# A change to a kernel

A Trainium2 kernel in Tile. Each change is traced through the code before it is run; then its result is given, and at the end why.

## The inputs

From the reference program:

~~~python
kernel_name = 'mk_adaln_ffn_d1_seqx_r4_8bed85'
~~~

The reference program's inputs, by name, type and shape:

~~~text
x: float32 [64, 64, 1024]
cond_128: float32 [64, 128]
fside_S_0: float32 [64]
L0_cond_weight: float32 [64, 16, 9]
L0_cond_c_weight: float32 [64, 128]
L0_ffn_gate: float32 [8, 16]
L0_ffn_kernel: float32 [1024, 1024]
L0_ffn_bias: float32 [1024]
L0_ffn_lora_A: float32 [16, 32, 1024]
L0_ffn_lora_B: float32 [16, 1024, 32]
L0_ffn_lora_A_shared: float32 [32, 1024]
L0_ffn_lora_B_shared: float32 [1024, 32]
~~~

## The kernel

This version passes the check below.

~~~python
from contextlib import ExitStack
import concourse.bass as bass
import concourse.tile as tile
from concourse import mybir
from concourse.masks import make_identity
from concourse._compat import with_exitstack
F32 = mybir.dt.float32
F32R = mybir.dt.float32r
ALU = mybir.AluOpType
PSUM = bass.MemoryType.PSUM
P = 128
NS, C, L = 64, 64, 1024
G, CG, OG, KW = 4, 16, 16, 9
D = 1024
NB, NL, R = 8, 16, 32
NT = NS // 2
BT = NT // NB
JB = 129
CH = ((0, 352), (352, 320), (672, 352))
CA = 1
DS = 3 * R
NBIAS = 2
AW = 8 * R
@with_exitstack
def adaln_ffn(ctx: ExitStack, tc: tile.TileContext, xt, x, tw, w0, w1, w2, la, lb, gt,
              las, lbs, cw, ct, fs, bias, out):
    nc = tc.nc
    wsrc = (w0, w1, w2)
    const = ctx.enter_context(tc.tile_pool(name="const", bufs=1))
    pcv = ctx.enter_context(tc.tile_pool(name="pcv", bufs=2, space=PSUM))
    pmm = ctx.enter_context(tc.tile_pool(name="pmm", bufs=5, space=PSUM))
    pax = ctx.enter_context(tc.tile_pool(name="pax", bufs=1, space=PSUM))
    raw = ctx.enter_context(tc.tile_pool(name="raw", bufs=4))
    dram = ctx.enter_context(tc.tile_pool(name="dram", bufs=2, space=bass.MemoryType.DRAM))
    work = ctx.enter_context(tc.tile_pool(name="work", bufs=2))
    def f32(t):
        return t.bitcast(F32)
    def hi_of(dst, src):
        nc.scalar.copy(dst, src)
    def lo_of(dst, src, hi, eng=None):
        (eng or nc.vector).tensor_tensor(dst, src, f32(hi), ALU.subtract)
    xin, xsp = {}, {}
    def load(i, parts=1):
        t = work.tile([P, G, 2, JB], F32, tag="xt", name=f"xt{i}", bufs=2)
        xin[i] = t
        n = G // parts
        return [lambda g=g: nc.sync.dma_start(t[:, g:g + n], xt[i][:, g:g + n]) for g in range(0, G, n)]
    def split(i, parts=1):
        t = xin.pop(i)
        h = work.tile([P, G, 2, JB], F32R, tag="xh", name=f"xh{i}", bufs=2)
        l = work.tile([P, G, 2, JB], F32R, tag="xl", name=f"xl{i}", bufs=2)
        n = G // parts
        xsp[i] = (h, l)
        def part(g):
            s = slice(g, g + n)
            hi_of(h[:, s], t[:, s])
            lo_of(l[:, s], t[:, s], h[:, s])
        return [lambda g=g: part(g) for g in range(0, G, n)]
    twr = work.tile([P, 2, G, P], F32, tag="v", name="twr", bufs=1)
    cwt = const.tile([P, G, P], F32, name="cwt")
    ctt = const.tile([P, NS], F32, name="ctt")
    fst = const.tile([P, G], F32, name="fst")
    gat = const.tile([P, NL, NB], F32, name="gat")
    x0 = load(0, 2)
    nc.sync.dma_start(twr[:, :, 0:2], tw[:, :, 0:2])
    x0[0]()
    nc.scalar.dma_start(ctt, ct)
    nc.scalar.dma_start(cwt, cw)
    nc.scalar.dma_start(fst, fs)
    nc.sync.dma_start(twr[:, :, 2:4], tw[:, :, 2:4])
    x0[1]()
    sar = work.tile([DS, D], F32, tag="xr", name="sar", bufs=2)
    sbr = work.tile([DS, D], F32, tag="xr", name="sbr", bufs=2)
    nc.scalar.dma_start(sar, las)
    nc.scalar.dma_start(sbr, lbs)
    nc.scalar.dma_start(gat, gt)
    th = const.tile([P, 2, G, P], F32R, name="th")
    tl = const.tile([P, 2, G, P], F32R, name="tl")
    s0 = split(0, 2)
    for n, g in enumerate((0, 2)):
        s = (slice(None), slice(None), slice(g, g + 2))
        hi_of(th[s], twr[s])
        lo_of(tl[s], twr[s], th[s])
        s0[n]()
    cadd = const.tile([P, G, NS], F32, name="cadd")
    pc = pmm.tile([P, G, NS], F32, tag="mm", name="pc")
    def context():
        for g in range(G):
            nc.tensor.matmul(pc[:, g, :], cwt[:, g, :], ctt, start=True, stop=True)
        nc.vector.tensor_tensor(cadd, pc, fst.unsqueeze(2).to_broadcast([P, G, NS]), ALU.add)
    ysp = {}
    def conv(i, parts=1):
        h, l = xsp.pop(i)
        v = work.tile([P, G, 2, P], F32, tag="v", name=f"v{i}", bufs=1)
        z = work.tile([P, 8, P], F32, tag="z", name=f"z{i}", bufs=1)
        for hf in range(2):
            ps = pcv.tile([P, 2, 2, P], F32, tag="cv", name=f"cv{i}_{hf}")
            for gg in range(2):
                g = 2 * hf + gg
                prods = [(kt, a, b) for kt in range(2) for a, b in ((th, h), (tl, h), (th, l))]
                for n, (kt, a, b) in enumerate(prods):
                    nc.tensor.matmul(ps[:, gg], a[:, kt, g, :], b[:, g, :, kt:kt + P],
                                     start=(n == 0), stop=(n == len(prods) - 1))
            if i == 0 and hf == 0:
                context()
            g0 = 2 * hf
            c = cadd[:, g0:g0 + 2, 2 * i:2 * i + 2]
            nc.vector.tensor_tensor(v[:, g0:g0 + 2], ps, c.unsqueeze(3).to_broadcast([P, 2, 2, P]), ALU.add)
            nc.vector.transpose(
                z[:, :, hf * 64:hf * 64 + 64].rearrange("p k (m o) -> p m k o", o=OG),
                v[:, g0:g0 + 2].rearrange("p g n j -> p (g n j)"))
        yh = work.tile([P, 8, P], F32R, tag="yh", name=f"yh{i}", bufs=2)
        yl = work.tile([P, 8, P], F32R, tag="yl", name=f"yl{i}", bufs=2)
        n = P // parts
        for m in range(0, P, n):
            s = (slice(None), slice(None), slice(m, m + n))
            hi_of(yh[s], z[s])
            lo_of(yl[s], z[s], yh[s])
        ysp[i] = (yh, yl)
    sa = work.tile([DS, 8, P], F32R, tag="ot", name="sa", bufs=2)
    sb = work.tile([DS, D], F32R, tag="ot", name="sb", bufs=2)
    def shared():
        for dst, src, q in ((sa.rearrange("r k p -> r (k p)"), sar, 2), (sb, sbr, 1)):
            hi_of(dst, src)
            rows = slice(q * R, q * R + R)
            lo_of(dst[rows, :], src[rows, :], dst[rows, :], nc.vector)
    wh = [const.tile([P, 8, 352], F32R, name=f"wh{c}") for c in range(3)]
    wl = [const.tile([P, 8, 352], F32R, name=f"wl{c}") for c in range(3)]
    wst = {}
    def wload(c):
        for k0 in range(0, 8, 2):
            wr = raw.tile([P, 2, CH[c][1]], F32, tag="st", name=f"wr{c}_{k0}")
            nc.sync.dma_start(wr, wsrc[c][:, k0:k0 + 2, :])
            wst[c, k0] = wr
    def fold(c, pool=()):
        c0, n = CH[c]
        for k0 in range(0, 8, 2):
            wr = wst.pop((c, k0))
            for k in (k0, k0 + 1):
                ps = pcv.tile([P, n], F32, tag="cv", name=f"pf{c}_{k}")
                nc.tensor.matmul(ps, sa[:, k, :], sb[:, c0:c0 + n], start=True, stop=True)
                nc.vector.tensor_tensor(wr[:, k - k0, :], wr[:, k - k0, :], ps, ALU.add)
            h, l = wh[c][:, k0:k0 + 2, :n], wl[c][:, k0:k0 + 2, :n]
            hi_of(h, wr)
            lo_of(l, wr, h, nc.gpsimd if k0 in pool else None)
    lora = const.tile([P, NL, 2, AW], F32, name="lora")
    def lload(w, n0, n):
        src = (la, lb)[w]
        nc.sync.dma_start(lora[:, n0:n0 + n, w, :], src[:, n0:n0 + n, :])
    bst = [const.tile([DS + NBIAS, D], F32R, name=f"bst{n}") for n in range(2)]
    eff = {}
    def mix(b, part, n, eng):
        s = (slice(None), part)
        if n == 0:
            if b not in eff:
                eff[b] = work.tile([P, 2, AW], F32, tag="eff", name=f"eff{b}", bufs=2)
            eng.tensor_scalar(eff[b][s], lora[:, 0][s], gat[:, 0, b:b + 1], None, ALU.mult)
        else:
            eng.scalar_tensor_tensor(eff[b][s], lora[:, n][s], gat[:, n, b:b + 1], eff[b][s],
                                     ALU.mult, ALU.add)
    def put_a(b):
        e = eff[b][:, 0].rearrange("p (k r) -> p k r", r=R)
        h = wh[CA][:, :, 320:352]
        hi_of(h, e)
        lo_of(wl[CA][:, :, 320:352], e, h)
    def put_b(b):
        t = work.tile([P, 2, AW], F32R, tag="bhl", name=f"bhl{b}", bufs=1)
        hi_of(t[:, 0], eff[b][:, 1])
        lo_of(t[:, 1], eff[b][:, 1], t[:, 0])
        sc = dram.tile([P, 2, AW], F32, tag="bsc", name=f"bsc{b}")
        nc.sync.dma_start(sc, f32(t))
        for q, part in enumerate((0, 1, 0)):
            nc.sync.dma_start(
                f32(bst[b % 2][q * R:q * R + R, :]).rearrange("r (c d) -> r c d", d=AW),
                sc[:, part].rearrange("(c r) d -> r c d", r=R))
    axt = [const.tile([DS + NBIAS, P], F32R, name=f"axt{n}") for n in range(2)]
    ident = const.tile([P, P], F32, name="ident")
    acc, axs, xrs, ots = {}, {}, {}, {}
    def residual(i):
        xrs[i] = work.tile([P, D], F32, tag="xr", name=f"xr{i}", bufs=2)
        nc.sync.dma_start(xrs[i], x[i * P:(i + 1) * P, :])
    def turn(i):
        pt = pax.tile([DS, P], F32, tag="ax", name=f"pt{i}")
        nc.tensor.transpose(pt, axs.pop(i).rearrange("p a r -> p (a r)"), ident)
        at = axt[i % 2]
        hi_of(at[0:DS, :], pt)
        lo_of(at[2 * R:3 * R, :], pt[2 * R:3 * R, :], at[2 * R:3 * R, :])
    def product(i, c, between=None):
        yh, yl = ysp[i]
        n = CH[c][1]
        m = n + R if c == CA else n
        ps = pmm.tile([P, 352], F32, tag="mm", name=f"mm{i}_{c}")
        acc[i, c] = ps
        for k in range(8):
            for q, (a, b) in enumerate(((yh, wh), (yh, wl), (yl, wh))):
                nc.tensor.matmul(ps[:, :m], a[:, k, :], b[c][:, k, :m],
                                 start=(k == 0 and q == 0), stop=(k == 7 and q == 2))
            if k == 3 and between:
                between()
        if c == CA:
            t = work.tile([P, 3, R], F32, tag="axs", name=f"axs{i}")
            nc.scalar.copy(t, ps[:, 320:352].unsqueeze(1).to_broadcast([P, 3, R]))
            axs[i] = t
    def finish(i, c):
        c0, n = CH[c]
        if i not in ots:
            ots[i] = work.tile([P, D], F32, tag="ot", name=f"ot{i}", bufs=2)
        ot, ps = ots[i], acc.pop((i, c))
        nc.tensor.matmul(ps[:, :n], axt[i % 2], bst[(i // BT) % 2][:, c0:c0 + n],
                         start=False, stop=True, skip_group_check=True)
        nc.vector.tensor_tensor(ot[:, c0:c0 + n], ps[:, :n], xrs[i][:, c0:c0 + n], ALU.add)
    def store(i, c0=0, n=D):
        nc.sync.dma_start(out[i * P:(i + 1) * P, c0:c0 + n], ots[i][:, c0:c0 + n])
    shared()
    wload(0)
    for f in load(1):
        f()
    lload(0, 0, 8)
    wload(2)
    lload(0, 8, 8)
    wload(1)
    lload(1, 0, 8)
    lload(1, 8, 8)
    bia = const.tile([P, 8], F32, name="bia")
    bih = const.tile([P, NBIAS, 8], F32R, name="bih")
    nc.scalar.dma_start(bia, bias)
    conv(0, 2)
    fold(0, pool=(2, 6))
    split(1)[0]()
    conv(1)
    product(0, 0)
    fold(2, pool=(0, 4))
    make_identity(nc, ident)
    for n in range(NL):
        mix(0, 0, n, nc.vector)
    product(1, 0)
    product(0, 2)
    hi_of(bih[:, 0, :], bia)
    lo_of(bih[:, 1, :], bia, bih[:, 0, :])
    for t in bst:
        for n in range(NBIAS):
            nc.sync.dma_start(f32(t[DS + n:DS + n + 1, :]).rearrange("o (p d) -> o p d", p=P), f32(bih[:, n, :]))
    for t in axt:
        nc.vector.memset(f32(t[DS:DS + NBIAS, :]), 1.0)
    residual(0)
    residual(1)
    fold(1)
    put_a(0)
    for n in range(NL):
        mix(0, 1, n, nc.vector)
    put_b(0)
    product(1, 2)
    product(0, 1)
    for f in load(2):
        f()
    split(2)[0]()
    conv(2)
    turn(0)
    product(1, 1)
    for c in range(3):
        finish(0, c)
    store(0)
    turn(1)
    both = slice(0, 2)
    for i in range(2, NT):
        if i + 1 < NT:
            for f in load(i + 1):
                f()
            split(i + 1)[0]()
            conv(i + 1)
        if i == 2:
            for c in range(3):
                finish(1, c)
            store(1)
        b = i // BT
        if i % BT == 0:
            put_a(b)
        if i % BT == 2 and b + 1 < NB:
            for n in range(NL):
                mix(b + 1, both, n, nc.vector)
            put_b(b + 1)
        residual(i)
        product(i, 1)
        product(i, 0, lambda: turn(i))
        finish(i, 1)
        finish(i, 0)
        product(i, 2)
        finish(i, 2)
        store(i)
def kernel(x, cond_128, fside_S_0, L0_cond_weight, L0_cond_c_weight, L0_ffn_gate, L0_ffn_kernel,
           L0_ffn_bias, L0_ffn_lora_A, L0_ffn_lora_B, L0_ffn_lora_A_shared, L0_ffn_lora_B_shared):
    import numpy as np
    import concourse.bacc as bacc
    from concourse.bass_utils import run_bass_kernel_spmd
    f = np.float32
    x, cond, fside, w, c_w, gate, kern, bias, lo_a, lo_b, sh_a, sh_b = (
        np.asarray(a) for a in (
            x, cond_128, fside_S_0, L0_cond_weight, L0_cond_c_weight, L0_ffn_gate, L0_ffn_kernel,
            L0_ffn_bias, L0_ffn_lora_A, L0_ffn_lora_B, L0_ffn_lora_A_shared, L0_ffn_lora_B_shared))
    xp = np.zeros((NS, C, 8 * JB), f)
    xp[:, :, 4:4 + L] = x
    xt = xp.reshape(NT, 2, G, CG, JB, 8).transpose(0, 5, 3, 2, 1, 4).reshape(NT, P, G, 2, JB)
    tw = np.zeros((8, CG, 2, G, 8, OG), f)
    wg = w.reshape(G, OG, CG, KW)
    for kt in range(2):
        for ti in range(8):
            for to in range(8):
                k = 8 * kt + ti - to
                if 0 <= k < KW:
                    tw[ti, :, kt, :, to, :] = wg[:, :, :, k].transpose(2, 0, 1)
    tw = tw.reshape(P, 2, G, P)
    wk = kern.reshape(4, 32, 4, 2, D).transpose(2, 1, 0, 3, 4).reshape(P, 8, D)
    ws = [wk[:, :, c0:c0 + n] for c0, n in CH]
    la = lo_a.reshape(NL, R, 4, 32, 4, 2).transpose(4, 3, 0, 2, 5, 1).reshape(P, NL, AW)
    lb = lo_b.reshape(NL, 4, AW, R).transpose(1, 3, 0, 2).reshape(P, NL, AW)
    gt = np.broadcast_to(gate.T.reshape(1, NL, NB), (P, NL, NB))
    las = sh_a.reshape(R, 4, 32, 4, 2).transpose(0, 1, 4, 3, 2).reshape(R, D)
    las = np.concatenate([las] * 3)
    lbs = np.concatenate([sh_b.T] * 3)
    cw = np.broadcast_to(c_w.T.reshape(P, G, 1, OG), (P, G, 8, OG)).reshape(P, G, P)
    fs = np.broadcast_to(fside.reshape(G, 1, OG), (G, 8, OG)).reshape(G, P).T
    xr = x.reshape(NT, 2, G, OG, L).transpose(0, 2, 1, 3, 4).reshape(NS * C, L)
    given = [xt, xr, tw, *ws, la, lb, gt, las, lbs, cw, cond.T, fs, bias.reshape(P, 8)]
    nc = bacc.Bacc("TRN2", target_bir_lowering=False, num_devices=1)
    arrays, args = {}, []
    for n, a in enumerate(given):
        a = np.ascontiguousarray(a)
        arrays[f"in_{n}_dram"] = a
        args.append(nc.dram_tensor(f"in_{n}_dram", a.shape, mybir.dt.from_np(a.dtype), kind="ExternalInput").ap())
    args.append(nc.dram_tensor("out_0_dram", (NS * C, D), F32, kind="ExternalOutput").ap())
    with tile.TileContext(nc) as tc:
        adaln_ffn(tc, *args)
    r = run_bass_kernel_spmd(nc, [arrays], core_ids=[0])
    return np.ascontiguousarray(
        r.results[0]["out_0_dram"].reshape(NT, G, 2, OG, L).transpose(0, 2, 1, 3, 4)).reshape(NS, C, L)
~~~

## The check

Each version is built for the chip and then run in the instruction-level simulator with its race detector on. The run must end, and the outputs must be finite and agree with the reference within bounds. A version can fail by a data race, a semaphore race, a deadlock, NaN or inf, wrong values, a read of memory that it has not written, or a refusal by the build. The simulator fills memory that was never written with NaN and refuses most reads of bytes that still belong to an earlier tile. Tile gives a tile its slot at its first write; tiles of one tag take their slots in the order in which the code first writes them, while other ready work may be reordered; a deadlock over slots is found when the kernel is built. The race detector takes semaphore waits and drains, with what follows from them, as order. Queue order serves between TensorE's matmuls and transposes, except in the row-tile case below; on another engine it does not order a compute instruction's write after an earlier compute instruction's read, whatever the distance. It also counts as data races, when nothing orders them, two engines on one PSUM bank and 32-partition quadrant, reads included; two matmuls from different row tiles of one tiling mode into one bank and quadrant; and two Pool instructions in which different Q7 cores both read or both write the same 16 partitions, the cores being counted from each operand's start partition. A wait on an engine's compute instruction covers its earlier compute instructions. Most reads of SBUF or PSUM bytes last written under another tensor's name are refused, padding included.

## Change 1, to the kernel above

~~~diff
--- before.py
+++ after.py
@@ -20,6 +20,8 @@
 CA = 1
 DS = 3 * R
 NBIAS = 2
+E = mybir.EngineType
+ORDERED = (E.PE, E.DVE, E.Activation, E.Pool, E.SP)
 AW = 8 * R
 @with_exitstack
 def adaln_ffn(ctx: ExitStack, tc: tile.TileContext, xt, x, tw, w0, w1, w2, la, lb, gt,
@@ -40,90 +42,58 @@
     def lo_of(dst, src, hi, eng=None):
         (eng or nc.vector).tensor_tensor(dst, src, f32(hi), ALU.subtract)
     xin, xsp = {}, {}
-    def load(i, parts=1):
-        t = work.tile([P, G, 2, JB], F32, tag="xt", name=f"xt{i}", bufs=2)
-        xin[i] = t
-        n = G // parts
-        return [lambda g=g: nc.sync.dma_start(t[:, g:g + n], xt[i][:, g:g + n]) for g in range(0, G, n)]
-    def split(i, parts=1):
-        t = xin.pop(i)
-        h = work.tile([P, G, 2, JB], F32R, tag="xh", name=f"xh{i}", bufs=2)
-        l = work.tile([P, G, 2, JB], F32R, tag="xl", name=f"xl{i}", bufs=2)
-        n = G // parts
-        xsp[i] = (h, l)
-        def part(g):
-            s = slice(g, g + n)
-            hi_of(h[:, s], t[:, s])
-            lo_of(l[:, s], t[:, s], h[:, s])
-        return [lambda g=g: part(g) for g in range(0, G, n)]
-    twr = work.tile([P, 2, G, P], F32, tag="v", name="twr", bufs=1)
-    cwt = const.tile([P, G, P], F32, name="cwt")
-    ctt = const.tile([P, NS], F32, name="ctt")
-    fst = const.tile([P, G], F32, name="fst")
-    gat = const.tile([P, NL, NB], F32, name="gat")
-    x0 = load(0, 2)
-    nc.sync.dma_start(twr[:, :, 0:2], tw[:, :, 0:2])
-    x0[0]()
-    nc.scalar.dma_start(ctt, ct)
-    nc.scalar.dma_start(cwt, cw)
-    nc.scalar.dma_start(fst, fs)
-    nc.sync.dma_start(twr[:, :, 2:4], tw[:, :, 2:4])
-    x0[1]()
-    sar = work.tile([DS, D], F32, tag="xr", name="sar", bufs=2)
-    sbr = work.tile([DS, D], F32, tag="xr", name="sbr", bufs=2)
-    nc.scalar.dma_start(sar, las)
-    nc.scalar.dma_start(sbr, lbs)
-    nc.scalar.dma_start(gat, gt)
+    def load(i, g=0, n=G):
+        if i not in xin:
+            xin[i] = work.tile([P, G, 2, JB], F32, tag="xt", name=f"xt{i}", bufs=2)
+        nc.sync.dma_start(xin[i][:, g:g + n], xt[i][:, g:g + n])
+    def split(i, g=0, n=G, eng=None):
+        if i not in xsp:
+            xsp[i] = [work.tile([P, G, 2, JB], F32R, tag=t, name=f"{t}{i}", bufs=2) for t in ("xh", "xl")]
+        t, (h, l) = xin[i], xsp[i]
+        s = slice(g, g + n)
+        hi_of(h[:, s], t[:, s])
+        lo_of(l[:, s], t[:, s], h[:, s], eng)
     th = const.tile([P, 2, G, P], F32R, name="th")
     tl = const.tile([P, 2, G, P], F32R, name="tl")
-    s0 = split(0, 2)
-    for n, g in enumerate((0, 2)):
-        s = (slice(None), slice(None), slice(g, g + 2))
-        hi_of(th[s], twr[s])
-        lo_of(tl[s], twr[s], th[s])
-        s0[n]()
     cadd = const.tile([P, G, NS], F32, name="cadd")
-    pc = pmm.tile([P, G, NS], F32, tag="mm", name="pc")
-    def context():
-        for g in range(G):
-            nc.tensor.matmul(pc[:, g, :], cwt[:, g, :], ctt, start=True, stop=True)
-        nc.vector.tensor_tensor(cadd, pc, fst.unsqueeze(2).to_broadcast([P, G, NS]), ALU.add)
-    ysp = {}
-    def conv(i, parts=1):
-        h, l = xsp.pop(i)
-        v = work.tile([P, G, 2, P], F32, tag="v", name=f"v{i}", bufs=1)
-        z = work.tile([P, 8, P], F32, tag="z", name=f"z{i}", bufs=1)
-        for hf in range(2):
-            ps = pcv.tile([P, 2, 2, P], F32, tag="cv", name=f"cv{i}_{hf}")
-            for gg in range(2):
-                g = 2 * hf + gg
-                prods = [(kt, a, b) for kt in range(2) for a, b in ((th, h), (tl, h), (th, l))]
-                for n, (kt, a, b) in enumerate(prods):
-                    nc.tensor.matmul(ps[:, gg], a[:, kt, g, :], b[:, g, :, kt:kt + P],
-                                     start=(n == 0), stop=(n == len(prods) - 1))
-            if i == 0 and hf == 0:
-                context()
-            g0 = 2 * hf
-            c = cadd[:, g0:g0 + 2, 2 * i:2 * i + 2]
-            nc.vector.tensor_tensor(v[:, g0:g0 + 2], ps, c.unsqueeze(3).to_broadcast([P, 2, 2, P]), ALU.add)
-            nc.vector.transpose(
-                z[:, :, hf * 64:hf * 64 + 64].rearrange("p k (m o) -> p m k o", o=OG),
-                v[:, g0:g0 + 2].rearrange("p g n j -> p (g n j)"))
-        yh = work.tile([P, 8, P], F32R, tag="yh", name=f"yh{i}", bufs=2)
-        yl = work.tile([P, 8, P], F32R, tag="yl", name=f"yl{i}", bufs=2)
-        n = P // parts
-        for m in range(0, P, n):
-            s = (slice(None), slice(None), slice(m, m + n))
-            hi_of(yh[s], z[s])
-            lo_of(yl[s], z[s], yh[s])
-        ysp[i] = (yh, yl)
+    cps, zs, ysp = {}, {}, {}
+    def conv(i, hf):
+        h, l = xsp[i]
+        ps = pcv.tile([P, 2, 2, P], F32, tag="cv", name=f"cv{i}_{hf}")
+        cps[i, hf] = ps
+        for gg in range(2):
+            g = 2 * hf + gg
+            prods = [(kt, a, b) for a, b in ((th, h), (tl, h), (th, l)) for kt in range(2)]
+            for n, (kt, a, b) in enumerate(prods):
+                nc.tensor.matmul(ps[:, gg], a[:, kt, g, :], b[:, g, :, kt:kt + P],
+                                 start=(n == 0), stop=(n == len(prods) - 1))
+    def turned(i, hf):
+        if hf == 0:
+            zs[i] = (work.tile([P, G, 2, P], F32, tag="v", name=f"v{i}", bufs=1),
+                     work.tile([P, 8, P], F32, tag="z", name=f"z{i}", bufs=1))
+        v, z = zs[i]
+        g0 = 2 * hf
+        c = cadd[:, g0:g0 + 2, 2 * i:2 * i + 2]
+        nc.vector.tensor_tensor(v[:, g0:g0 + 2], cps.pop((i, hf)),
+                                c.unsqueeze(3).to_broadcast([P, 2, 2, P]), ALU.add)
+        nc.vector.transpose(
+            z[:, :, hf * 64:hf * 64 + 64].rearrange("p k (m o) -> p m k o", o=OG),
+            v[:, g0:g0 + 2].rearrange("p g n j -> p (g n j)"))
+    def halves(i, m=0, n=P):
+        if i not in ysp:
+            ysp[i] = [work.tile([P, 8, P], F32R, tag=t, name=f"{t}{i}", bufs=2) for t in ("yh", "yl")]
+        yh, yl = ysp[i]
+        z = zs[i][1][:, :, m:m + n]
+        hi_of(yh[:, :, m:m + n], z)
+        lo_of(yl[:, :, m:m + n], z, yh[:, :, m:m + n])
+    sar = work.tile([DS, 8, P], F32, tag="xr", name="sar", bufs=2)
+    sbr = work.tile([DS, D], F32, tag="xr", name="sbr", bufs=2)
     sa = work.tile([DS, 8, P], F32R, tag="ot", name="sa", bufs=2)
     sb = work.tile([DS, D], F32R, tag="ot", name="sb", bufs=2)
-    def shared():
-        for dst, src, q in ((sa.rearrange("r k p -> r (k p)"), sar, 2), (sb, sbr, 1)):
-            hi_of(dst, src)
-            rows = slice(q * R, q * R + R)
-            lo_of(dst[rows, :], src[rows, :], dst[rows, :], nc.vector)
+    def shared(dst, src, q):
+        hi_of(dst, src)
+        rows = slice(q * R, q * R + R)
+        lo_of(dst[rows], src[rows], dst[rows], nc.gpsimd)
     wh = [const.tile([P, 8, 352], F32R, name=f"wh{c}") for c in range(3)]
     wl = [const.tile([P, 8, 352], F32R, name=f"wl{c}") for c in range(3)]
     wst = {}
@@ -132,32 +102,32 @@
             wr = raw.tile([P, 2, CH[c][1]], F32, tag="st", name=f"wr{c}_{k0}")
             nc.sync.dma_start(wr, wsrc[c][:, k0:k0 + 2, :])
             wst[c, k0] = wr
-    def fold(c, pool=()):
+    def fold(c, k0, eng=None):
         c0, n = CH[c]
-        for k0 in range(0, 8, 2):
-            wr = wst.pop((c, k0))
-            for k in (k0, k0 + 1):
-                ps = pcv.tile([P, n], F32, tag="cv", name=f"pf{c}_{k}")
-                nc.tensor.matmul(ps, sa[:, k, :], sb[:, c0:c0 + n], start=True, stop=True)
-                nc.vector.tensor_tensor(wr[:, k - k0, :], wr[:, k - k0, :], ps, ALU.add)
-            h, l = wh[c][:, k0:k0 + 2, :n], wl[c][:, k0:k0 + 2, :n]
-            hi_of(h, wr)
-            lo_of(l, wr, h, nc.gpsimd if k0 in pool else None)
+        wr = wst.pop((c, k0))
+        for k in (k0, k0 + 1):
+            ps = pcv.tile([P, n], F32, tag="cv", name=f"pf{c}_{k}")
+            nc.tensor.matmul(ps, sa[:, k, :], sb[:, c0:c0 + n], start=True, stop=True)
+            nc.vector.tensor_tensor(wr[:, k - k0, :], wr[:, k - k0, :], ps, ALU.add)
+        h, l = wh[c][:, k0:k0 + 2, :n], wl[c][:, k0:k0 + 2, :n]
+        hi_of(h, wr)
+        lo_of(l, wr, h, eng)
     lora = const.tile([P, NL, 2, AW], F32, name="lora")
+    gat = const.tile([P, NL, NB], F32, name="gat")
     def lload(w, n0, n):
-        src = (la, lb)[w]
-        nc.sync.dma_start(lora[:, n0:n0 + n, w, :], src[:, n0:n0 + n, :])
+        nc.sync.dma_start(lora[:, n0:n0 + n, w, :], (la, lb)[w][:, n0:n0 + n, :])
     bst = [const.tile([DS + NBIAS, D], F32R, name=f"bst{n}") for n in range(2)]
     eff = {}
-    def mix(b, part, n, eng):
+    def mix(b, part, ns):
         s = (slice(None), part)
-        if n == 0:
-            if b not in eff:
-                eff[b] = work.tile([P, 2, AW], F32, tag="eff", name=f"eff{b}", bufs=2)
-            eng.tensor_scalar(eff[b][s], lora[:, 0][s], gat[:, 0, b:b + 1], None, ALU.mult)
-        else:
-            eng.scalar_tensor_tensor(eff[b][s], lora[:, n][s], gat[:, n, b:b + 1], eff[b][s],
-                                     ALU.mult, ALU.add)
+        if b not in eff:
+            eff[b] = work.tile([P, 2, AW], F32, tag="eff", name=f"eff{b}", bufs=2)
+        for n in ns:
+            if n == 0:
+                nc.vector.tensor_scalar(eff[b][s], lora[:, 0][s], gat[:, 0, b:b + 1], None, ALU.mult)
+            else:
+                nc.vector.scalar_tensor_tensor(eff[b][s], lora[:, n][s], gat[:, n, b:b + 1], eff[b][s],
+                                               ALU.mult, ALU.add)
     def put_a(b):
         e = eff[b][:, 0].rearrange("p (k r) -> p k r", r=R)
         h = wh[CA][:, :, 320:352]
@@ -179,28 +149,26 @@
     def residual(i):
         xrs[i] = work.tile([P, D], F32, tag="xr", name=f"xr{i}", bufs=2)
         nc.sync.dma_start(xrs[i], x[i * P:(i + 1) * P, :])
+    def product(i, c, ks=range(8)):
+        yh, yl = ysp[i]
+        n = CH[c][1]
+        m = n + R if c == CA else n
+        if ks[0] == 0:
+            acc[i, c] = pmm.tile([P, 352], F32, tag="mm", name=f"mm{i}_{c}")
+        ps = acc[i, c]
+        for k in ks:
+            for q, (a, b) in enumerate(((yh, wh), (yh, wl), (yl, wh))):
+                nc.tensor.matmul(ps[:, :m], a[:, k, :], b[c][:, k, :m],
+                                 start=(k == 0 and q == 0), stop=(k == 7 and q == 2))
+    def lora_out(i):
+        axs[i] = work.tile([P, 3, R], F32, tag="axs", name=f"axs{i}")
+        nc.scalar.copy(axs[i], acc[i, CA][:, 320:352].unsqueeze(1).to_broadcast([P, 3, R]))
     def turn(i):
         pt = pax.tile([DS, P], F32, tag="ax", name=f"pt{i}")
         nc.tensor.transpose(pt, axs.pop(i).rearrange("p a r -> p (a r)"), ident)
         at = axt[i % 2]
         hi_of(at[0:DS, :], pt)
         lo_of(at[2 * R:3 * R, :], pt[2 * R:3 * R, :], at[2 * R:3 * R, :])
-    def product(i, c, between=None):
-        yh, yl = ysp[i]
-        n = CH[c][1]
-        m = n + R if c == CA else n
-        ps = pmm.tile([P, 352], F32, tag="mm", name=f"mm{i}_{c}")
-        acc[i, c] = ps
-        for k in range(8):
-            for q, (a, b) in enumerate(((yh, wh), (yh, wl), (yl, wh))):
-                nc.tensor.matmul(ps[:, :m], a[:, k, :], b[c][:, k, :m],
-                                 start=(k == 0 and q == 0), stop=(k == 7 and q == 2))
-            if k == 3 and between:
-                between()
-        if c == CA:
-            t = work.tile([P, 3, R], F32, tag="axs", name=f"axs{i}")
-            nc.scalar.copy(t, ps[:, 320:352].unsqueeze(1).to_broadcast([P, 3, R]))
-            axs[i] = t
     def finish(i, c):
         c0, n = CH[c]
         if i not in ots:
@@ -211,82 +179,157 @@
         nc.vector.tensor_tensor(ot[:, c0:c0 + n], ps[:, :n], xrs[i][:, c0:c0 + n], ALU.add)
     def store(i, c0=0, n=D):
         nc.sync.dma_start(out[i * P:(i + 1) * P, c0:c0 + n], ots[i][:, c0:c0 + n])
-    shared()
+    twr = work.tile([P, 2, G, P], F32, tag="v", name="twr", bufs=1)
+    cwt = const.tile([P, G, P], F32, name="cwt")
+    ctt = const.tile([P, NS], F32, name="ctt")
+    fst = const.tile([P, G], F32, name="fst")
+    bia = const.tile([P, 8], F32, name="bia")
+    bih = const.tile([P, NBIAS, 8], F32R, name="bih")
+    for g in (0, 2):
+        nc.scalar.dma_start(twr[:, :, g:g + 2], tw[:, :, g:g + 2])
+        load(0, g, 2)
+    nc.gpsimd.dma_start(ctt, ct)
+    nc.gpsimd.dma_start(cwt, cw)
+    nc.gpsimd.dma_start(fst, fs)
+    nc.gpsimd.dma_start(gat, gt)
+    nc.gpsimd.dma_start(bia, bias)
+    for t in axt:
+        nc.gpsimd.memset(f32(t[DS:DS + NBIAS, :]), 1.0)
+    make_identity(nc, ident)
+    nc.sync.dma_start(sar, las)
+    nc.sync.dma_start(sbr, lbs)
+    load(1)
     wload(0)
-    for f in load(1):
-        f()
+    wload(2)
     lload(0, 0, 8)
-    wload(2)
     lload(0, 8, 8)
     wload(1)
+    load(2)
     lload(1, 0, 8)
     lload(1, 8, 8)
-    bia = const.tile([P, 8], F32, name="bia")
-    bih = const.tile([P, NBIAS, 8], F32R, name="bih")
-    nc.scalar.dma_start(bia, bias)
-    conv(0, 2)
-    fold(0, pool=(2, 6))
-    split(1)[0]()
-    conv(1)
-    product(0, 0)
-    fold(2, pool=(0, 4))
-    make_identity(nc, ident)
-    for n in range(NL):
-        mix(0, 0, n, nc.vector)
-    product(1, 0)
-    product(0, 2)
+    residual(0)
+    for g in (0, 2):
+        s = (slice(None), slice(None), slice(g, g + 2))
+        hi_of(th[s], twr[s])
+        lo_of(tl[s], twr[s], th[s])
+        split(0, g, 2)
+    conv(0, 0)
+    pc = pmm.tile([P, G, NS], F32, tag="mm", name="pc")
+    for g in range(G):
+        nc.tensor.matmul(pc[:, g, :], cwt[:, g, :], ctt, start=True, stop=True)
+    nc.vector.tensor_tensor(cadd, pc, fst.unsqueeze(2).to_broadcast([P, G, NS]), ALU.add)
+    shared(sa, sar, 2)
+    shared(sb, sbr, 1)
+    conv(0, 1)
+    turned(0, 0)
+    turned(0, 1)
+    split(1, 0, 2)
+    halves(0, 0, 64)
+    halves(0, 64, 64)
+    split(1, 2, 2)
+    conv(1, 0)
+    turned(1, 0)
+    fold(0, 0, nc.gpsimd)
+    conv(1, 1)
+    turned(1, 1)
+    product(0, 0, range(0, 2))
+    fold(0, 2, nc.gpsimd)
+    product(0, 0, range(2, 4))
+    halves(1)
+    fold(0, 4, nc.gpsimd)
+    product(0, 0, range(4, 6))
+    fold(0, 6, nc.gpsimd)
+    product(0, 0, range(6, 8))
+    fold(2, 0, nc.gpsimd)
+    product(1, 0, range(0, 3))
+    fold(2, 2, nc.gpsimd)
+    product(1, 0, range(3, 6))
+    fold(2, 4, nc.gpsimd)
+    product(1, 0, range(6, 8))
+    product(0, 2, range(0, 3))
+    fold(2, 6, nc.gpsimd)
+    product(0, 2, range(3, 8))
+    mix(0, 0, range(0, 8))
+    fold(1, 0, nc.gpsimd)
+    product(1, 2, range(0, 2))
+    fold(1, 2, nc.gpsimd)
+    product(1, 2, range(2, 4))
+    mix(0, 0, range(8, 16))
+    fold(1, 4)
+    product(1, 2, range(4, 6))
+    put_a(0)
+    fold(1, 6)
+    product(1, 2, range(6, 8))
+    split(2)
     hi_of(bih[:, 0, :], bia)
     lo_of(bih[:, 1, :], bia, bih[:, 0, :])
     for t in bst:
         for n in range(NBIAS):
             nc.sync.dma_start(f32(t[DS + n:DS + n + 1, :]).rearrange("o (p d) -> o p d", p=P), f32(bih[:, n, :]))
-    for t in axt:
-        nc.vector.memset(f32(t[DS:DS + NBIAS, :]), 1.0)
-    residual(0)
+    product(0, 1)
+    lora_out(0)
+    mix(0, 1, range(0, 16))
+    put_b(0)
     residual(1)
-    fold(1)
-    put_a(0)
-    for n in range(NL):
-        mix(0, 1, n, nc.vector)
-    put_b(0)
-    product(1, 2)
-    product(0, 1)
-    for f in load(2):
-        f()
-    split(2)[0]()
-    conv(2)
+    conv(2, 0)
     turn(0)
-    product(1, 1)
+    conv(2, 1)
     for c in range(3):
         finish(0, c)
     store(0)
+    turned(2, 0)
+    turned(2, 1)
+    product(1, 1)
+    lora_out(1)
+    load(3)
+    halves(2)
     turn(1)
+    split(3)
     both = slice(0, 2)
+    done = {}
     for i in range(2, NT):
+        b = i // BT
+        if i + 2 < NT:
+            load(i + 2)
+        residual(i)
         if i + 1 < NT:
-            for f in load(i + 1):
-                f()
-            split(i + 1)[0]()
-            conv(i + 1)
+            conv(i + 1, 0)
+            conv(i + 1, 1)
         if i == 2:
             for c in range(3):
                 finish(1, c)
             store(1)
-        b = i // BT
+        if i + 1 < NT:
+            turned(i + 1, 0)
+            turned(i + 1, 1)
+            halves(i + 1)
         if i % BT == 0:
             put_a(b)
-        if i % BT == 2 and b + 1 < NB:
-            for n in range(NL):
-                mix(b + 1, both, n, nc.vector)
-            put_b(b + 1)
-        residual(i)
+        if i + 2 < NT:
+            split(i + 2)
         product(i, 1)
-        product(i, 0, lambda: turn(i))
+        lora_out(i)
+        product(i, 0, range(0, 4))
+        turn(i)
+        product(i, 0, range(4, 8))
         finish(i, 1)
         finish(i, 0)
+        if b + 1 < NB:
+            n0, n1 = done.get(b, 0), NL * (i % BT + 1) // BT
+            mix(b + 1, both, range(n0, n1))
+            done[b] = n1
+            if n1 == NL:
+                put_b(b + 1)
         product(i, 2)
         finish(i, 2)
         store(i)
+    last = {}
+    nosync = mybir.DependencyInfo(mybir.DependencyClass.NoSync, mybir.DependencyReason.DATA)
+    for ins in list(nc.cur_bb.bb.instructions):
+        if ins.engine in ORDERED:
+            if ins.engine in last:
+                tc.add_manual_dep(ins, last[ins.engine].name, nosync, reason="issue order")
+            last[ins.engine] = ins
 def kernel(x, cond_128, fside_S_0, L0_cond_weight, L0_cond_c_weight, L0_ffn_gate, L0_ffn_kernel,
            L0_ffn_bias, L0_ffn_lora_A, L0_ffn_lora_B, L0_ffn_lora_A_shared, L0_ffn_lora_B_shared):
     import numpy as np
~~~

### Trace

1. The diff, hunk by hunk.
- Hunk 1: adds `E` and `ORDERED`, five engines.
- Hunk 2: `load` and `split` emit directly (tags xt, xh, xl, bufs 2). `conv` is cut into `conv` (tag cv), `turned` (tags v, z, bufs 1) and `halves` (yh, yl). `prods` is reordered. `sar` becomes `[DS, 8, P]` (tag xr). The low part of `shared` moves to `nc.gpsimd`.
- Hunk 3: `fold` works per `k0`; `mix` takes a range; `gat` moves.
- Hunk 4: `product` takes `ks`; `lora_out` is separate (tag axs).
- Hunk 5: a new prologue order, Pool DMAs, a Pool memset of `axt`, `load(2)` and `residual(0)` moved early, a new loop order, `mix` spread over trips, and a NoSync chain of every instruction to its predecessor on the same engine.

2. The chain. `tc.add_manual_dep(ins, last[ins.engine].name, nosync)` has the later instruction first and the earlier one's name second. Read as intended, each engine issues in program order. Read in reverse, it contradicts data edges such as the chain on `eff[b]` and forms a cycle at once. The body of `add_manual_dep` is not printed. The trace takes program order, under which any wait for a slot blocks everything behind it on that queue.

3. SP queue in program order: load(0) in two parts, `sar`, `sbr`, load(1), wload(0) ×4, wload(2) ×4, lload ×2, wload(1) ×4, load(2), lload ×2, residual(0), the bias DMAs, put_b(0), residual(1), store(0), load(3).
- Tag st has 4 slots. `wr2_0` needs the slot of `wr0_0`, freed by `fold(0, 0)`. That needs `sa`, `sb`, `wr0_0`, and PE work ahead of it (conv 0, `pc`, conv(1, 0)), all fed by DMAs ahead of `wr2_0`. `wr1_*` waits for fold(2, *), fed by wload(2), which is ahead too.
- load(2) needs the slot of `xt0`, freed by split(0). residual(0) needs the slot of `sar`, freed by `shared(sa, sar, 2)`. No wait here points backwards in the queue.

4. Tags v and cv in the prologue. `v0` takes the slot of `twr`, whose readers are the `th`/`tl` ops, earlier on ACT and DVE. `z1` in turned(1, 0) follows both halves(0, ...) calls. On cv with 2 slots: cv0_0 and cv0_1 are freed by turned(0, *); cv1_0 by turned(1, 0); pf0_0 and pf0_1 by the adds in `fold`; then cv1_1. Each release precedes the next writer in program order.

5. Tag mm, 5 slots. `pc` is freed by the `cadd` add. Then mm0_0, mm1_0, mm0_2, mm1_2, mm0_1 fill all 5. finish(0, *) frees three before `product(1, 1)`. In trip 2, finish(1, *) precedes `product(2, 1)`. Later trips hold at most 3. The count never exceeds 5.

6. Partial products against folds. product(0, 0, range(2, 4)) follows fold(0, 2), and ranges 4–6 and 6–8 follow their folds. product(0, 2, range(0, 3)) follows fold(2, 0), (2, 2), (2, 4); range(3, 8) follows fold(2, 6). product(0, 1) follows all fold(1, *) and put_a(0). Every k is written before it is read. The fold matmuls go to cv banks, so the open mm groups keep their bits.

7. Tags yh and yl, 2 slots. halves(2) needs `yh0` free, whose last reader product(0, 1) is earlier. halves(3) in trip 2 needs `yh1`, last read by product(1, 1) before the loop. halves(i+1) needs `yh(i-1)`, done in the previous trip. These close.

8. Tags xt, xh, xl. load(3) needs `xt1`, freed by split(1). Trip 2 opens with load(4), which needs `xt2`, freed by split(2) in the prologue. load(i+2) in trip i needs `xt(i)`, split two trips before. split(4) needs `xh2`, read by conv(2, *) in the prologue. All earlier.

9. Tag xr, 2 slots: `sar`, `sbr`, `xr0`, `xr1`, `xr2`. In trip 2, `residual(2)` now stands before finish(1, *). Does `xr2` wait on `xr1`? `xr0` is freed by finish(0, *) in the prologue, so one slot is free and `xr2` takes it. On SP, store(1) follows and waits only for finish(1). In trip 3, `xr3` takes the slot of `xr1`, freed in trip 2. No cycle.

10. Tag ot, 2 slots: `sa`, `sb`, `ot0`, `ot1`, `ot2`. `sa` and `sb` are freed after fold(1, 6). `ot2` needs store(0), issued long before. `ot3` needs store(1). On SP, load(i+2) and residual(i) follow store(i-1), and neither blocks a needed store.

11. `axt` and `axs`. turn(1) writes `axt[1]` before the loop; finish(1, *) reads it in trip 2; turn(3) overwrites it in trip 3. turn(2) overwrites `axt[0]` after finish(0, *). `lora_out` now comes right after each product(i, 1), and turn(i) pops it. The ACT read of mm bank columns 320:352 precedes finish(i, 1) on the same tile, which Tile orders.

12. The spread `mix`, BT = 4. Trip 2: b = 0, n0 = 0, n1 = 16·3//4 = 12. Trip 3: 12 to 16, then put_b(1). Trip 4: put_a(1), mix(2) 0 to 4; then 4–8, 8–12, 12–16 with put_b(2) in trip 7. put_b(2) writes `bst[0]`, last read in trip 3. finish(7, 2) reads `bst[1]`, untouched. put_b(1) in trip 3 writes `bst[1]` while trip 3 uses `bst[0]`. `eff2` in trip 4 needs `eff0`, freed after put_a(0) and put_b(0). For b = 7 no mix runs. All 16 terms are summed. mix(0, 1) reads lora w = 1, loaded behind wload(1) on SP, and stands on DVE after all folds.

13. `nc.sync.dma_start(sar, las)`: the destination is now `[96, 8, 128]` and `las` is `[96, 1024]`. The element counts agree at 1024 per partition, and both are contiguous. Whether `dma_start` accepts different ranks is not printed; the bias DMA pairs `[1, 128, 8]` with `[128, 8]`, which also differ in rank. No fault follows from the printed lines.

14. Pool work. `lo_of(dst[rows], src[rows], dst[rows], nc.gpsimd)` runs on partitions 64:96 of `sa`, then 32:64 of `sb`, all SBUF. Counting cores from each operand's start partition, cores 0 and 1 serve them. The memsets write partitions 96:98 of `axt[0]` and `axt[1]`, different tensors, by core 0. Do different cores touch the same 16 partitions? `make_identity` writes partitions 96:112 of `ident` with core 6, directly after the memsets wrote 96:98 with core 0. The Trainium skill, "GPSIMD Engine Reference", states that consecutive Pool instructions are no barrier between cores. The bytes differ, being separate tensors. Likewise the `sa` op and the later fold ops on 128 partitions share partitions but not bytes. fold(0, 0)'s Pool op waits on a DVE add behind a matmul that waited for both `shared` ops, which orders that pair. `shared` writes 64:96 while `make_identity` wrote 64:96 of another tensor with cores 4 and 5. If the rule counts partitions regardless of bytes and nothing orders the pair, this is a race; if it counts overlapping accesses it is not. The body of `make_identity` is not printed.

15. Weighing. No slot cycle appears under program order, and every read has an earlier writer. The open risks are the direction and acceptance of the chain loop (step 2), the rank of `sar` (step 13) and the Pool core rule (step 14); none is shown to fail by the printed lines. The riskiest traced access is `residual(2)` ahead of finish(1, *), closed by the prologue's `finish(0, c)`. The forecast is a pass, with moderate confidence.

Verdict before the run: it passes the check (chance of passing: 57 in 100).

### Result

The version passed the check.

## Why change 1 passed

A near version deadlocked:

~~~text
DeadlockException: Deadlock detected!
Tile mm1_1_567 (needed by I-568, InstMatmult from kernel.py::161) is waiting for a slot of tag 'mm' of pool 'pmm' (bufs=5); all of that tag's slots are held by mm0_0_257, mm0_1_478, mm0_2_359, mm1_0_318, mm1_2_409.
If the tiles on a line above must be live at the same time, raise bufs= for their tag or give some of them another tag.
  line 374, in kernel: with tile.TileContext(nc) as tc:
~~~

From that version to this one:

~~~diff
--- before.py
+++ after.py
@@ -275,11 +275,11 @@
     turn(0)
     conv(2, 1)
+    for c in range(3):
+        finish(0, c)
+    store(0)
     turned(2, 0)
     turned(2, 1)
     product(1, 1)
     lora_out(1)
-    for c in range(3):
-        finish(0, c)
-    store(0)
     load(3)
     halves(2)
~~~

The tightest place is tag `mm` of `pmm`, `bufs=5`. After `product(0, 1)` five accumulators are open: `mm0_0`, `mm1_0`, `mm0_2`, `mm1_2`, `mm0_1`. A slot comes free only after the matmul and the add in `finish`. The change puts `for c in range(3): finish(0, c)` ahead of `product(1, 1)`, so the work that frees three slots no longer stands behind the first write of `mm1_1`.

The near version has `product(1, 1)` first. The message shows `mm1_1_567`, needed by the matmul I-568, waiting on exactly those five tiles. Their `finish` matmuls stand behind I-568 in TensorE program order, and the `add_manual_dep` loop with `reason="issue order"` holds that order. Tile found this while building, so no program existed.

The original kernel also writes `product(1, 1)` before `finish(0, c)`. It has no such chain, so ready work could be reordered and the `finish(0, c)` matmuls could likely move ahead; the near version without the chain is not run.

The rule comes from the code and the message: once issue order is pinned per engine and a tag's slots are all held, the work that frees one may not stand behind the write that needs it on the same engine, nor depend on work that stands there. The pass settles nothing about Pool behaviour on the chip.

The trace in hindsight. The forecast was right. Step 5 decided it: "finish(0, *) frees three before `product(1, 1)`", counted under the program order assumed in step 2. Step 10 is false for trip 2: there `load(4)` and `residual(2)` stand before `store(1)` on SP, not after it, as step 9 itself says. No cycle follows, since `xt2` and `xr0` are freed in the prologue. Step 15 named `residual(2)` as the riskiest access; the full `mm` tag was tighter, though the same `finish(0, c)` loop closes both. Step 5 did not note that the original has the opposite order. Steps 2, 13 and 14 rested on left-out lines: `add_manual_dep`, `dma_start` and `make_identity`, whose cores in step 14 were a guess. The result settles that the chain builds without a cycle, that the `[DS, 8, P]` destination `sar` is accepted, and that the detector flagged no Pool pair.

To carry over. When a change chains each engine's instructions into program order, recount every pool tag's live tiles in that order against `bufs`, even for call sequences that passed before. When the tag's slots are all held, the instruction that frees one must not stand behind the first write that needs it on the same engine, nor depend on work that stands there.
